# A change to a kernel

A Trainium2 kernel in raw Bass. Each change is traced through the code before it is run; then its result is given, and at the end why.

## The inputs

From the reference program:

~~~python
kernel_name = 'mk_perceiver_d2_seqx_r4_8c0ce6'
~~~

The reference program's inputs, by name, type and shape:

~~~text
x: float32 [2, 256, 256]
ctx_1024: float32 [2, 4096, 256]
mask_1x1xSxS2_ik1: int32 [1, 1, 256, 4096]
L0_xattn_wq: float32 [256, 256]
L0_xattn_wk: float32 [256, 256]
L0_xattn_wv: float32 [256, 256]
L0_xattn_wo: float32 [256, 256]
L0_xattn_rel_bias: float32 [32, 16]
L0_attn_W_in: float32 [256, 1024]
L0_attn_conv_w: float32 [512, 1, 4]
L0_attn_conv_b: float32 [512]
L0_attn_W_x: float32 [512, 33]
L0_attn_A_log: float32 [512, 16]
L0_attn_D_param: float32 [512]
L0_attn_W_out: float32 [512, 256]
L0_ffn_W_r: float32 [256, 256]
L0_ffn_W_k: float32 [256, 256]
L0_ffn_W_v: float32 [256, 256]
L0_ffn_mu_r: float32 [256]
L0_ffn_mu_k: float32 [256]
L1_xattn_Wq: float32 [256, 256]
L1_xattn_bq: float32 [256]
L1_xattn_Wk: float32 [256, 256]
L1_xattn_bk: float32 [256]
L1_xattn_Wv: float32 [256, 256]
L1_xattn_bv: float32 [256]
L1_xattn_Wo: float32 [256, 256]
L1_xattn_bo: float32 [256]
L1_attn_time_decay: float32 [256]
L1_attn_time_first: float32 [256]
L1_attn_key_w: float32 [256, 256]
L1_attn_value_w: float32 [256, 256]
L1_attn_recep_w: float32 [256, 256]
L1_attn_out_w: float32 [256, 256]
L1_ffn_w_gate: float32 [1024, 256]
L1_ffn_w_up: float32 [1024, 256]
L1_ffn_w_down: float32 [256, 1024]
~~~

## The kernel

This version passes the check below. Parts that the changes do not touch are left out, as marked.

~~~python
from contextlib import ExitStack
import numpy as np
import concourse.bass as bass
from concourse import mybir
F32 = mybir.dt.float32
BF16 = mybir.dt.bfloat16
I32 = mybir.dt.int32
ALU = mybir.AluOpType
ACT = mybir.ActivationFunctionType
AX = mybir.AxisListType
B, T, D = 2, 256, 256
S = 4096
H, DH = 16, 16
R = B * T
RT = R // 128
KC = D // 128
CH = 512
NCH = B * S // CH
HG = 4
NG = H // HG
NT = S // 128
QT = NT // 4
VW = DH + 1
ROWS = 6 * DH
KROWS = ROWS + 3
DI = 512
DC = DI // 128
NS = 16
NB = 32
TW = 512
RW = 384
VEC = 640
FI = 1024
FC = FI // 128
MASKED = -1e20
LOWEST = -3.0e38
ROUND = 12582912.0
EPS = 1e-5
UNITS = 2 * HG * (S // CH)
SPREAD = 28
def units_before(i):
    return min(UNITS, -(-UNITS * i // SPREAD))
def unit(u):
    q, r = divmod(u, UNITS // 4)
    hh, r = divmod(r, 4)
    tt, c2 = divmod(r, 2)
    return q, hh, tt, 2 * q + c2
def build(nc, A, out):
    ctx = ExitStack()
    with ctx:
        def sb(name, shape, dt):
            return ctx.enter_context(nc.sbuf_tensor(name, shape, dt))
        sems = {}
        def sem(name):
            if name not in sems:
                sems[name] = ctx.enter_context(nc.semaphore(name))
            return sems[name]
        k_dram = [nc.dram_tensor(f"k_parts{L}", (H, 3 * DH, B * S), BF16, kind="Internal").ap() for L in range(2)]
        v_dram = [nc.dram_tensor(f"v_ones{L}", (NG, 128, B * NT * HG * VW), F32, kind="Internal").ap() for L in range(2)]
        q_dram = [nc.dram_tensor(f"q_parts{L}", (3, H * DH, R), BF16, kind="Internal").ap() for L in range(2)]
        bias_dram = nc.dram_tensor("bias_parts", (H, 3, 2 * VEC), BF16, kind="Internal").ap()
        x = sb("x", [128, RT, D], F32)
        xn = sb("xn", [128, RT, D], F32)
        xnT = sb("xnT", [128, KC, R], F32)
        wo_pad = sb("wo_pad", [128, NG, D], F32)
        identf = sb("identf", [128, 128], F32)
        identb = sb("identb", [128, 128], BF16)
        flipb = sb("flipb", [128, 128], BF16)
        zsel = sb("zsel", [128, HG], F32)
        onesf = sb("onesf", [128, 128], F32)
        bcself = sb("bcself", [96, 32], F32)
        bcsel = sb("bcsel", [96, 32], BF16)
        stats = sb("stats", [128, RT, 6], F32)
        mv = sb("mv", [128, RT, 2], F32)
        vare = sb("vare", [128, RT], F32)
        nhalf = sb("nhalf", [128, RT], F32)
        rstd = sb("rstd", [128, RT], F32)
        mx = sb("mx", [128, 8, 8], F32)
        mneg = sb("mneg", [128, 8], F32)
        mres = sb("mres", [128, 8], F32)
        mparts = sb("mparts", [128, 3, 8], BF16)
        zr = sb("zr", [128, 64], F32)
        cols = sb("cols", [128, 64], F32)
        fsc = sb("fsc", [128, 48], F32)
        acoef = sb("acoef", [128, DC * NS], F32)
        Kz = [sb(f"Kz{b}", [128, HG, S], BF16) for b in range(B)]
        Tz = sb("Tz", [128, H * 3 * TW], BF16)
        Vz = sb("Vz", [128, B, NT * HG * VW], F32)
        Qz = sb("Qz", [128, H * R], BF16)
        Pz = sb("Pz", [128, 8960], F32)
        OT = sb("OT", [128, NG, R], F32)
        PS = ctx.enter_context(nc.psum_tensor("PS", [128, 8, 512], F32))
        K0, K1 = (Kz[b][:, :, :].rearrange("p h s -> p (h s)").bitcast(F32) for b in range(B))
        Vf = Vz[:, :, :].rearrange("p a b -> p (a b)")
        Qf = Qz[:, :].bitcast(F32)
        OTf = OT[:, :, :].rearrange("p g r -> p (g r)")
        junk = Pz[:, 8192:8960].bitcast(BF16).rearrange("p (a n) -> p a n", a=3)
        def probs(i):
            return Pz[:, 1024 * (i % 4):1024 * (i % 4) + 1024]
        def ctxb(s):
            return Pz[:, 1024 * s:1024 * s + 1024].rearrange("p (k s) -> p k s", k=KC)
        def kb(s, half, part):
            o = 2048 + 1536 * s + 256 * (3 * half + part)
            return Pz[:, o:o + 256].bitcast(BF16)
        def kres(half):
            return Pz[:, 5120 + 512 * half:5632 + 512 * half]
        def vb(s):
            return Pz[:, 6144 + 1088 * s:6144 + 1088 * s + 1088].rearrange("p (g w) -> p g w", g=NG)
        def tile3(zone, o, c, n):
            return zone[:, o:o + c * n].rearrange("p (c n) -> p c n", c=c)
        wk = [tile3(Vf, 0, KC, D), tile3(K0, 0, KC, D)]
        wv = [tile3(Vf, 512, KC, D), tile3(K0, 512, KC, D)]
        wq = [tile3(Vf, 1024, KC, D), tile3(Pz, 1536, KC, D)]
        win = tile3(K0, 1536, KC, 2 * DI)
        wx = tile3(K0, 3584, DC, 2 * NS + 1)
        wout = tile3(K0, 3716, DC, D)
        wr = tile3(Pz, 0, KC, D)
        wkey = tile3(Pz, 512, KC, D)
        wval = tile3(Pz, 1024, KC, D)
        relb = Vf[0:NB, 1600:1600 + H]
        onehot = Vf[0:NB, 1664:1664 + 2 * VEC]
        bvec = OTf[0:H, 128:128 + 2 * VEC]
        bres = Vf[0:H, 2944:2944 + 2 * VEC]
        bpart = [z.bitcast(BF16) for z in (OTf[0:H, 1408:1408 + VEC], K1[0:H, 3600:3600 + VEC], bres[:, 0:VEC])]
        bias_rows = Tz[:, 0:HG * 3 * RW].rearrange("p (h n) -> p h n", n=RW)
        bias_cols = Tz[:, HG * 3 * RW:HG * 3 * (RW + TW)].rearrange("p (h n) -> p h n", n=TW)
        qf = [tile3(K1, 0, 2, R), tile3(Pz, 2048, 2, R)]
        qr = [tile3(K1, 1024, 2, R), tile3(Pz, 3072, 2, R)]
        qpart = [[tile3(z, o + 512 * a, 2, R // 2).bitcast(BF16) for a in range(3)] for z, o in ((K1, 2048), (Qf, 0))]
        bo_row = Pz[:, 8640:8896]
        maskall = Tz[:, 0:4 * S]
        masks = Tz[:, 0:2 * S].rearrange("p (t s) -> p t s", t=2)
        maskTs = Tz[:, 2 * S:4 * S].rearrange("p (i t) -> p i t", i=NT)
        gateq = Tz[:, 4 * S:4 * S + KC * FI].rearrange("p (k n) -> p k n", k=KC)
        upq = Tz[:, 4 * S + KC * FI:4 * S + 2 * KC * FI].rearrange("p (k n) -> p k n", k=KC)
        downq = Tz[:, 4 * S + 2 * KC * FI:4 * S + 2 * KC * FI + FC * D].rearrange("p (k n) -> p k n", k=FC)
        maski = [K0[:, 6400:7424].bitcast(I32), K1[:, 7168:8192].bitcast(I32)]
        XW = T + 3
        xin = K1[:, 0:DC * B * XW].rearrange("p (m b t) -> p m b t", m=DC, b=B)
        xc = tile3(K1, 2072, DC, R)
        uu = tile3(K1, 4120, DC, R)
        dt = K1[:, 6168:6680]
        abar = [tile3(Vf, 0, DC, R), tile3(K1, 0, DC, R)]
        dbx = [tile3(Vf, 2048, DC, R), tile3(K1, 2072, DC, R)]
        res = tile3(Qf, 0, DC, R)
        Bc = [Qf[:, 2048:2560], Qf[:, 3072:3584]]
        Cc = [Qf[:, 2560:3072], Qf[:, 3584:4096]]
        tmp = Qf[:, 3072:3584]
        tmp2 = Qf[:, 3584:4096]
        hc = tile3(OTf, 0, DC, R)
        bcp = Tz[0:96, 24064:24576]
        bt32 = Pz[0:32, 8320:8576].bitcast(BF16)
        yg = tile3(K1, 0, DC, R)
        xcd = hc
        ysum = [PS[:, m_, :] for m_ in range(2)] + \
            [Tz[:, 4 * S + 1024 * m_:4 * S + 1024 * m_ + 1024].bitcast(F32) for m_ in range(2)]
        xr = tile3(Vf, 0, KC, R)
        xk = tile3(Vf, 1024, KC, R)
        rg = tile3(Vf, 2048, RT, D)
        ka = tile3(Qf, 0, KC, R)
        kq = tile3(Qf, 1024, KC, R)
        gated = tile3(Qf, 2048, RT, D)
        CB, CD, CW = 0, 4, 8
        CMR, CMK, CNR, CNK = 24, 26, 28, 30
        CBQ, CBK, CBV = 32, 34, 36
        CTD, CTF, CDP = 40, 42, 44
        def col(c):
            return cols[:, c:c + 1]
        block = ctx.enter_context(nc.Block())
        chain = [0]
        def mark(i_):
            chain[0] += 1
            i_.then_inc(sem("dve_chain"), 1)
        def settle(e):
            e.wait_ge(sem("dve_chain"), chain[0])
        def link(e, i_):
            mark(i_)
            settle(e)
        def kv_load(e, L, i, s):
            e.dma_start(ctxb(s), A["ctxT"][bass.ds(2 * i + s, 1)].rearrange("o p k s -> (o p) k s")).then_inc(sem(f"kv_ctx{s}"), 16)
        def kv_load_ahead(e, L, i, s):
            e.wait_ge(sem("kv_vps"), 2 * (2 * i + s + NCH * L + 1))
            kv_load(e, L, i + 1, s)
        def kv_store(e, L, i, s):
            c = 2 * i + s
            for half in range(2):
                e.wait_ge(sem(f"kv_lo{half}"), c + NCH * L + 2)
                for part in range(3):
                    dst = k_dram[L].rearrange("h (a d) s -> h a d s", a=3)[8 * half:8 * half + 8, part, :, bass.ds(c * CH, CH)]
                    e.dma_start(dst, kb(s, half, part)).then_inc(sem(f"kv_kstored{s}"), 16)
            e.wait_ge(sem("kv_vcopied"), 4 * (c + NCH * L) + 6)
            w = 4 * HG * VW
            e.dma_start(v_dram[L].rearrange("g p w -> p g w")[:, :, bass.ds(c * w, w)], vb(s))\
                .then_inc(sem(f"kv_vstored{s}"), 16)
        def kv_pe(e, L, i, s, between=None):
            c = 2 * i + s + NCH * L
            e.wait_ge(sem(f"kv_ctx{s}"), 16 * (i + NCH // 2 * L + 1))
            for half in range(2):
                e.wait_ge(sem(f"kv_res{half}"), c + 1)
# ... lines 200 to 214 left out
        def kv_value_tile(s, half, st):
            t = 2 * half + st
            to = vb(s).rearrange("p g (t h w) -> p g t h w", t=4, w=VW)[:, :, t, :, 0:DH]
            return to, PS[:, 6, st * D:st * D + D].rearrange("p (g h d) -> p g h d", g=NG, d=DH)
        def kv_act(e, L, i, s):
            c = 2 * i + s + NCH * L
            e.wait_ge(sem(f"kv_kstored{s}"), 96 * (i + NCH // 2 * L + 1))
            for half in range(2):
                e.wait_ge(sem(f"kv_kps{half}"), c + 1)
                e.activation(kb(s, half, 0), PS[:, 4 + half, :], ACT.Identity,
                             bias=col(CBK + half) if L else 0.0).then_inc(sem(f"kv_hi{half}"), 1)
                if half == 0:
                    e.wait_ge(sem(f"kv_vstored{s}"), 16 * (i + NCH // 2 * L + 1))
                    e.wait_ge(sem("kv_vps"), 2 * c + 1)
                    for st in range(2):
# ... lines 230 to 234 left out
        def kv_dve(e, L, i, s, between=None):
            c = 2 * i + s + NCH * L
            for half in range(2):
                if between and half == 0:
                    between(0)
                e.wait_ge(sem(f"kv_hi{half}"), c + 1)
# ... lines 241 to 250 left out
                if half == 1:
                    e.wait_ge(sem(f"kv_vstored{s}"), 16 * (i + NCH // 2 * L + 1))
                    e.wait_ge(sem("kv_vps"), 2 * c + 2)
                    for st in range(2):
# ... lines 255 to 258 left out
        def kv_pool(e, L, i, s):
            c = 2 * i + s + NCH * L
            for half in range(2):
                e.wait_ge(sem(f"kv_mid{half}"), c + 1)
                e.tensor_tensor(kb(s, half, 2), kres(half), kb(s, half, 1), ALU.subtract)\
                    .then_inc(sem(f"kv_lo{half}"), 1)
        def kv_begin(e, L):
            for s in range(2):
                v = vb(s).rearrange("p g (t w) -> p g t w", w=VW)
                for g in range(NG):
                    e.memset(v[:, g, :, DH:VW], 1.0).then_inc(sem("kv_ones"), 1)
            e.wait_ge(sem("kv_ones"), 2 * NG * (L + 1))
        def kv_credits(e):
            for half in range(2):
                e.sem_inc(sem(f"kv_res{half}"), 1)
                e.sem_inc(sem(f"kv_lo{half}"), 1)
            e.sem_inc(sem("kv_vcopied"), 2)
            for s in range(2):
                e.sem_inc(sem(f"kv_kstored{s}"), 96)
                e.sem_inc(sem(f"kv_vstored{s}"), 16)
        def ln_dve(e, k, transposed=True):
            for r in range(RT):
                mark(e.bn_stats(stats[:, r, :], x[:, r, :]))
            settle(e)
            for r in range(RT):
                mark(e.bn_aggr(mv[:, r, :], stats[:, r, :]))
            settle(e)
            e.tensor_scalar(vare[:, :], mv[:, :, 1], EPS, None, ALU.add).then_inc(sem("ln_var"), 1)
            e.wait_ge(sem("ln_rstd"), k + 1)
            for r in range(RT):
                e.tensor_scalar(xn[:, r, :], x[:, r, :], mv[:, r, 0:1], rstd[:, r:r + 1], ALU.subtract, ALU.mult)\
                    .then_inc(sem("ln_norm"), 1)
            if transposed:
                e.wait_ge(sem("ln_tps"), 2 * k + 2)
                e.tensor_copy(xnT[:, 1, :], PS[:, 1, :]).then_inc(sem("ln_T"), 1)
        def ln_pool(e, k):
            e.wait_ge(sem("ln_var"), k + 1)
            e.tensor_tensor(rstd[:, :], vare[:, :], nhalf[:, :], ALU.pow).then_inc(sem("ln_rstd"), 1)
        def ln_pe(e, k):
            for c in range(KC):
                for r in range(RT):
                    e.wait_ge(sem("ln_norm"), RT * k + r + 1)
                    m = e.transpose(PS[:, c, r * 128:r * 128 + 128], xn[:, r, c * 128:c * 128 + 128], identf[:, :])
                m.then_inc(sem("ln_tps"), 1)
        def ln_act(e, k):
            e.wait_ge(sem("ln_tps"), 2 * k + 1)
            e.activation(xnT[:, 0, :], PS[:, 0, :], ACT.Identity).then_inc(sem("ln_T"), 1)
        def q_pe(e, L, k):
            e.wait_ge(sem("ln_T"), 2 * (k + 1))
            e.wait_ge(sem(f"ld_wq{L}"), 16)
            for half in range(2):
                for c in range(KC):
                    m = e.matmul(PS[:, 2 + half, :], wq[L][:, c, half * 128:half * 128 + 128], xnT[:, c, :],
                                 start=(c == 0), stop=(c == KC - 1))
                m.then_inc(sem("q_ps"), 1)
        def q_dve(e, L):
            for half in range(2):
                e.wait_ge(sem("q_ps"), 2 * L + half + 1)
                if L == 0:
                    mark(e.tensor_copy(qf[L][:, half, :], PS[:, 2 + half, :]))
                else:
                    mark(e.tensor_scalar(qf[L][:, half, :], PS[:, 2 + half, :], col(CBQ + half), float(DH) ** -0.5,
                                         ALU.add, ALU.mult))
            settle(e)
            e.tensor_copy(qpart[L][0], qf[L]).then_inc(sem("q_part"), 1)
            e.wait_ge(sem("q_part"), 3 * L + 1)
            link(e, e.tensor_tensor(qr[L], qf[L], qpart[L][0], ALU.subtract))
            e.tensor_copy(qpart[L][1], qr[L]).then_inc(sem("q_part"), 1)
            e.wait_ge(sem("q_part"), 3 * L + 2)
            e.tensor_tensor(qpart[L][2], qr[L], qpart[L][1], ALU.subtract).then_inc(sem("q_part"), 1)
        def q_store(e, L):
            for part in range(3):
                e.wait_ge(sem("q_part"), 3 * L + part + 1)
                e.dma_start(q_dram[L][part].rearrange("(h p) r -> p h r", h=2), qpart[L][part])\
                    .then_inc(sem("q_stored"), 16)
        def q_load(e, L):
            e.wait_ge(sem("q_stored"), 3 * 16 * (L + 1))
            for rows, part in enumerate([0, 0, 0, 1, 1, 2]):
                e.dma_start(Qz[DH * rows:DH * rows + DH, :].rearrange("p (h r) -> p h r", h=H),
                            q_dram[L][part].rearrange("(h d) r -> d h r", d=DH)).then_inc(sem("q_loaded"), 16)
        UBANK = (4, 5, 7)
        def at_group(g, scale, more=0):
            return g[0] * scale + (g[1] * scale + more)
        def at_step(L, g, b, scale, more=0):
            return at_group(g, 2 * scale, (2 * NG * L + b) * scale + more)
        def at_load_keys(e, L, g, b, q):
            w = S // 4
            for rows in (3 * DH, 2 * DH, DH):
                r0 = {3: 0, 2: 3, 1: 5}[rows // DH] * DH
                src = k_dram[L][bass.ds(at_group(g, HG), HG), 0:rows, b * S + q * w:b * S + q * w + w]
                e.dma_start(Kz[b][r0:r0 + rows, :, q * w:q * w + w], src.rearrange("h r s -> r h s"))\
                    .then_inc(sem(f"at_k{b}{q}"), 16)
        def at_load_values(e, L, g, b, q):
            w = QT * HG * VW
            o = b * NT * HG * VW + q * w
            src = v_dram[L][bass.ds(at_group(g, 1), 1), :, o:o + w].rearrange("g p w -> (g p) w")
            e.dma_start(Vz[:, b, q * w:q * w + w], src).then_inc(sem(f"at_v{b}{q}"), 16)
        def at_load(e, L, g, b):
            for q in range(4):
                e.wait_ge(sem("at_pv"), at_step(L, g, b, NT, QT * (q + 1) + 4 - 2 * NT))
                at_load_keys(e, L, g, b, q)
                at_load_values(e, L, g, b, q)
        def at_pe_unit(e, L, g, b, u, banks=UBANK):
            q, hh, tt, c = unit(u)
            if u % (UNITS // 4) == 0:
                e.wait_ge(sem(f"at_k{b}{q}"), at_group(g, 48, 48 * (NG * L + 1)))
            bank = banks[u % 3]
            e.wait_ge(sem("at_seen"), at_step(L, g, b, UNITS, u + 1))
            bias = L == 0 and c == 0
            m = e.matmul(PS[:, bank, :], Qz[0:ROWS, bass.ds(at_group(g, 4 * R, hh * R + b * T + tt * 128), 128)],
                         Kz[b][0:ROWS, hh, c * CH:c * CH + CH], start=True, stop=not bias, skip_group_check=bias)
            if bias:
                if b == 0 and u == 0:
                    e.wait_ge(sem("bias_rows"), at_group(g, 16, 16))
                w = (2 + tt) * 128
                for part in range(3):
                    m = e.matmul(PS[:, bank, 0:w], flipb[:, :], bias_rows[:, hh * 3 + part, RW - w:RW],
                                 start=False, stop=(part == 2), skip_group_check=True)
            m.then_inc(sem("at_unit"), 1)
        def at_pe_rows(e, L, g, b):
            e.wait_ge(sem("at_mparts"), at_step(L, g, b, 1, 1))
            for hh in range(HG):
                p0 = 96 - 32 * (hh // 2)
                for tt in range(2):
                    o = (hh % 2) * T + tt * 128
                    m = e.matmul(PS[p0:p0 + 3, 4, o:o + 128], mparts[:, :, 2 * hh + tt], identb[:, :],
                                 start=True, stop=True)
            m.then_inc(sem("at_rows"), 1)
        def at_pe_scores(e, L, g, b, i):
            if L == 0 and b == 0 and i == 0:
                e.wait_ge(sem("bias_cols"), at_group(g, 16, 16))
            if i == 0:
                e.wait_ge(sem("at_qrows"), at_step(L, g, b, 2, 2))
            e.wait_ge(sem("at_exp"), at_step(L, g, b, NT, i + 1))
            for hh in range(HG):
                bank = 2 * (i % 2) + hh // 2
                o = (hh % 2) * T
                if L == 1 and (hh == 0 or hh == 2 and i < 2):
                    e.matmul(PS[:, bank, :].rearrange("p (h t) -> p h t", h=2), identb[:, :],
                             maskTs[:, i:i + 1, :].broadcast_to([128, 2, T]), start=True, stop=False,
                             skip_group_check=True)
                elif L == 1 and hh == 2:
                    e.wait_ge(sem("at_masked"), at_step(0, g, b, NT - 2, i - 1))
                q = Qz[0:KROWS, bass.ds(at_group(g, 4 * R, hh * R + b * T), T)]
                bias = L == 0 and i < 3
                m = e.matmul(PS[:, bank, o:o + T], Kz[b][0:KROWS, hh, i * 128:i * 128 + 128], q,
                             start=(L == 0), stop=not bias, skip_group_check=True)
                if bias:
                    near = 128 if i == 2 else 0
                    for part in range(3):
                        c = 256 - 128 * i
                        m = e.matmul(PS[:, bank, o + near:o + T], flipb[:, :], bias_cols[:, hh * 3 + part, c + near:c + T],
                                     start=False, stop=(part == 2), skip_group_check=True)
            m.then_inc(sem("at_scores"), 1)
        def at_pe_values(e, L, g, b, i):
            if i == 0:
                e.wait_ge(sem("at_ocopied"), at_step(L, g, b, 1, 2))
            if i % QT == 0:
                e.wait_ge(sem(f"at_v{b}{i // QT}"), at_group(g, 16, 16 * (NG * L + 1)))
            e.wait_ge(sem("at_exp"), at_step(L, g, b, NT, i + 3))
            for hh in range(HG):
                o = (i * HG + hh) * VW
                m = e.matmul(PS[32 * hh:32 * hh + VW, 6, 0:T], Vz[:, b, o:o + VW],
                             probs(i)[:, hh * T:hh * T + T], start=(i == 0), stop=(i == NT - 1),
                             skip_group_check=True)
            m.then_inc(sem("at_pv"), 1)
        def at_pe_step(e, L, cur, nxt):
            for i in range(NT):
                if nxt and i == NT - 2:
                    at_pe_rows(e, L, *nxt)
                if i + 1 < NT:
                    at_pe_scores(e, L, *cur, i + 1)
                elif nxt:
                    at_pe_scores(e, L, *nxt, 0)
                if nxt:
                    for u in range(units_before(i), units_before(i + 1)):
                        at_pe_unit(e, L, *nxt, u)
                at_pe_values(e, L, *cur, i)
        def at_dve_unit(e, L, g, b, u, banks=UBANK):
            q, hh, tt, c = unit(u)
            ps = PS[:, banks[u % 3], :]
            e.wait_ge(sem("at_unit"), at_step(L, g, b, UNITS, u + 1))
            to = mx[:, 2 * hh + tt, c:c + 1]
            if L == 0:
                e.tensor_reduce(to, ps, AX.X, ALU.max).then_inc(sem("at_seen"), 1)
            else:
                e.sem_inc(sem("at_turn"), 1)
                e.tensor_tensor_reduce(junk[:, u % 3, :], ps, masks[:, tt, c * CH:c * CH + CH], 1.0, LOWEST,
                                       ALU.add, ALU.max, to).then_inc(sem("at_seen"), 1)
        def at_dve_units(e, L, g, b):
            for u in range(UNITS):
                at_dve_unit(e, L, g, b, u)
            at_dve_top(e, L, g, b)
        def at_dve_top(e, L, g, b):
            e.wait_ge(sem("at_seen"), at_step(L, g, b, UNITS, UNITS + 3))
            e.tensor_reduce(mneg[:, :], mx[:, :, :], AX.X, ALU.max, negate=True).then_inc(sem("at_top"), 1)
            e.wait_ge(sem("at_top"), at_step(L, g, b, 4, 1))
            e.tensor_copy(mparts[:, 0, :], mneg[:, :]).then_inc(sem("at_top"), 1)
            e.wait_ge(sem("at_top"), at_step(L, g, b, 4, 2))
            e.tensor_tensor(mres[:, :], mneg[:, :], mparts[:, 0, :], ALU.subtract).then_inc(sem("at_top"), 1)
            e.wait_ge(sem("at_top"), at_step(L, g, b, 4, 3))
            e.tensor_copy(mparts[:, 1, :], mres[:, :]).then_inc(sem("at_top"), 1)
            e.wait_ge(sem("at_top"), at_step(L, g, b, 4, 4))
            e.tensor_tensor(mparts[:, 2, :], mres[:, :], mparts[:, 1, :], ALU.subtract)\
                .then_inc(sem("at_mparts"), 1)
        def at_act_rows(e, L, g, b):
            e.wait_ge(sem("at_rows"), at_step(L, g, b, 1, 1))
            for k in range(2):
                p0 = 96 - 32 * k
                to = Qz[96:99, bass.ds(at_group(g, 4 * R, 2 * k * R), 2 * R)].rearrange("p (h r) -> p h r", h=2)
                e.activation(to[:, :, b * T:b * T + T], PS[p0:p0 + 3, 4, :].rearrange("p (h t) -> p h t", h=2),
                             ACT.Identity).then_inc(sem("at_qrows"), 1)
        def at_act_out(e, L, g, b):
            e.wait_ge(sem("at_pv"), at_step(L, g, b, NT, NT + 4))
            if L == 1:
                e.wait_ge(sem("wq_done"), 1)
            e.activation(OTf[:, bass.ds(at_group(g, R, b * T), T)], PS[:, 6, 0:T], ACT.Identity)\
                .then_inc(sem("at_ocopied"), 1)
        def at_act_step(e, L, cur, nxt, before):
            for i in range(NT):
                e.wait_ge(sem("at_scores"), at_step(L, *cur, NT, i + 1))
                e.wait_ge(sem("at_pv"), at_step(L, *cur, NT, i + 1))
                e.activation(probs(i), PS[:, 2 * (i % 2):2 * (i % 2) + 2, :].rearrange("p a n -> p (a n)"), ACT.Exp)\
                    .then_inc(sem("at_exp"), 1)
                if L == 1 and i + 2 < NT:
                    e.wait_ge(sem("at_exp"), at_step(L, *cur, NT, i + 3))
                    e.activation(PS[:, 2 * (i % 2) + 1, :].rearrange("p (h t) -> p h t", h=2),
                                 maskTs[:, i + 2:i + 3, :].broadcast_to([128, 2, T]), ACT.Identity)\
                        .then_inc(sem("at_masked"), 1)
                if i == 0 and before:
                    at_act_out(e, L, *before)
                if i == NT // 2 and L == 1 and not nxt:
                    tm_act_decay(e)
                if i == NT - 2 and nxt:
                    at_act_rows(e, L, *nxt)
        def at_begin(e):
            e.sem_inc(sem("at_seen"), 3)
            e.sem_inc(sem("at_exp"), 2)
            e.sem_inc(sem("at_pv"), 4)
            e.sem_inc(sem("at_ocopied"), 2)
        def bias_table(g, more, width):
            of = bias_dram[bass.ds(at_group(g, HG), HG)]
            return bass.AP(of.tensor, of.offset + more, [[1, 128], [2 * VEC, 3 * HG], [1, width]])
        def bias_load_rows(e, g, first=False):
            if not first:
                e.wait_ge(sem("at_seen"), at_step(0, (g[0], g[1] - 1), 1, UNITS, UNITS // 4 + 3))
            e.dma_start(bias_rows, bias_table(g, VEC + 1, RW)).then_inc(sem("bias_rows"), 16)
        def bias_load_cols(e, g, first=False):
            if not first:
                e.wait_ge(sem("at_scores"), at_step(0, (g[0], g[1] - 1), 1, NT, 3))
            e.dma_start(bias_cols, bias_table(g, 0, TW)).then_inc(sem("bias_cols"), 16)
        def at_load_all(e, L):
            with e.Fori(1, NG) as g:
                if L == 0:
                    bias_load_rows(e, (g, 0))
                at_load(e, L, (g, 0), 0)
                if L == 0:
                    bias_load_cols(e, (g, 0))
                at_load(e, L, (g, 0), 1)
        def at_pe(e, L):
            e.wait_ge(sem("q_loaded"), 6 * 16 * (L + 1))
            if L == 1:
                for u in range(UNITS):
                    at_pe_unit(e, L, (0, 0), 0, u)
            at_pe_rows(e, L, (0, 0), 0)
            e.wait_ge(sem("at_ones"), B * HG * (L + 1))
            at_pe_scores(e, L, (0, 0), 0, 0)
            with e.Fori(0, NG - 1) as g:
                at_pe_step(e, L, ((g, 0), 0), ((g, 0), 1))
                at_pe_step(e, L, ((g, 0), 1), ((g, 1), 0))
            last = (0, NG - 1)
            at_pe_step(e, L, (last, 0), (last, 1))
            at_pe_step(e, L, (last, 1), None)
        def at_dve(e, L):
            if L == 0:
                at_dve_top(e, L, (0, 0), 0)
                at_dve_units(e, L, (0, 0), 1)
            with e.Fori(1 - L, NG) as g:
                at_dve_units(e, L, (g, 0), 0)
                at_dve_units(e, L, (g, 0), 1)
        EARLY = (0, 1, 2)
        def early_units(do, e, i, s, cuts):
            def between(place):
                for k in range(*cuts[place:place + 2]):
                    do(e, 0, (0, 0), 0, UNITS // 4 * (i - 4) + 8 * s + k, EARLY)
            return between
        def at_act_ones(e, b, hh):
            e.activation(Kz[b][ROWS:KROWS, hh, :], onesf[ROWS:KROWS, 0:1].broadcast_to([3, S]), ACT.Identity)\
                .then_inc(sem("at_ones"), 1)
        def at_act(e, L):
            if L == 1:
                e.wait_ge(sem("rows_proj"), PROJ["ssm"] + RT)
                e.wait_ge(sem("mask_done"), 16)
                for hh in range(HG):
                    for b in range(B):
                        at_act_ones(e, b, hh)
            at_act_rows(e, L, (0, 0), 0)
            at_act_step(e, L, ((0, 0), 0), ((0, 0), 1), None)
            with e.Fori(1, NG) as g:
                at_act_step(e, L, ((g, -1), 1), ((g, 0), 0), ((g, -1), 0))
                at_act_step(e, L, ((g, 0), 0), ((g, 0), 1), ((g, -1), 1))
            last = (0, NG - 1)
            at_act_step(e, L, (last, 1), None, (last, 0))
            at_act_out(e, L, last, 1)
        zwide = Qf[:, 0:64 * 32]
        def fin_pe(e, L):
            e.wait_ge(sem("at_ocopied"), 2 * NG * (L + 1) + 2)
            e.wait_ge(sem("ld_small"), 16 * 7)
            for g in range(NG):
                for r in range(RT):
                    o = (g * RT + r) * HG
                    m = e.matmul(PS[:, 0, o:o + HG], OT[:, g, r * 128:r * 128 + 128], zsel[:, :], start=True, stop=True)
            m.then_inc(sem("fin_z"), 1)
            e.wait_ge(sem("fin_zwide"), L + 1)
            for g in range(NG):
                for r in range(RT):
                    o = (g * RT + r) * 128
                    m = e.matmul(PS[:, 1 + g, r * 128:r * 128 + 128], zwide[:, o:o + 128], identf[:, :], start=True, stop=True)
                m.then_inc(sem("fin_zb"), 1)
            e.wait_ge(sem("fin_o"), NG * (L + 1))
            e.wait_ge(sem(f"ld_wo{L}"), 64)
            for r in range(RT):
                for g in range(NG):
                    m = e.matmul(PS[:, 5 + 2 * (r // 2), (r % 2) * D:(r % 2) * D + D], OT[:, g, r * 128:r * 128 + 128],
                                 wo_pad[:, g, :], start=(g == 0), stop=(g == NG - 1))
                m.then_inc(sem("fin_proj"), 1)
        def fin_dve(e, L):
            e.wait_ge(sem("fin_z"), L + 1)
            link(e, e.reciprocal(zr[:, :], PS[:, 0, 0:64]))
            e.tensor_copy(zwide.rearrange("p (a m) -> p a m", m=32), zr[:, :].unsqueeze(2).broadcast_to([128, 64, 32]))\
                .then_inc(sem("fin_zwide"), 1)
            for g in range(NG):
                e.wait_ge(sem("fin_zb"), NG * L + g + 1)
                i_ = e.tensor_tensor(OT[:, g, :], OT[:, g, :], PS[:, 1 + g, :], ALU.mult)
                if L == 0:
                    i_.then_inc(sem("fin_o"), 1)
                else:
                    link(e, i_)
                    e.tensor_scalar(OT[:, g, :], OT[:, g, :], col(CBV + g), None, ALU.add).then_inc(sem("fin_o"), 1)
            for rr in range(RT // 2):
                e.wait_ge(sem("fin_proj"), RT * L + 2 * rr + 2)
                xx = x[:, 2 * rr:2 * rr + 2, :]
                mark(e.tensor_tensor(xx, xx, PS[:, 5 + 2 * rr, :].rearrange("p (r d) -> p r d", r=2), ALU.add))
            settle(e)
        PROJ = {"ssm": 0, "mix": RT, "tm": 2 * RT}
        def proj_pe(e, lhs, w, n):
            for r in range(RT):
                for m_ in range(n):
                    m = e.matmul(PS[:, 2 + r // 2, (r % 2) * D:(r % 2) * D + D], lhs(m_, r), w[:, m_, :],
                                 start=(m_ == 0), stop=(m_ == n - 1))
                m.then_inc(sem("rows_proj"), 1)
        def proj_dve(e, name):
            for rr in range(RT // 2):
                e.wait_ge(sem("rows_proj"), PROJ[name] + 2 * rr + 2)
                xx = x[:, 2 * rr:2 * rr + 2, :]
                mark(e.tensor_tensor(xx, xx, PS[:, 2 + rr, :].rearrange("p (r d) -> p r d", r=2), ALU.add))
            settle(e)
        def ssm_slots(e, slot):
            with e.Fori(0, NS // 2 - 1) as i:
                slot(i, 0)
                slot(i, 1)
            slot(NS // 2 - 1, 0)
            slot(NS // 2 - 1, 1, more=False)
        def ssm_pe(e):
            e.wait_ge(sem("ln_T"), 4)
            e.wait_ge(sem("ld_mid"), 16 * 5)
            for m_ in range(2 * DC):
                if m_ >= 4:
                    e.wait_ge(sem("ssm_xr"), m_ - 3)
                for k in range(KC):
                    m = e.matmul(PS[:, (2 + m_) % 4, :], win[:, k, m_ * 128:m_ * 128 + 128], xnT[:, k, :],
                                 start=(k == 0), stop=(k == KC - 1))
                m.then_inc(sem("ssm_in"), 1)
            e.wait_ge(sem("ssm_xr"), 2 * DC)
            e.wait_ge(sem("ssm_xc"), DC)
            for k in range(DC):
                m = e.matmul(PS[:, 2, :], wx[:, k, 0:1].broadcast_to([128, 128]), xc[:, k, :],
                             start=(k == 0), stop=(k == DC - 1))
            m.then_inc(sem("ssm_zps"), 1)
            for k in range(DC):
                m = e.matmul(PS[0:2 * NS, 3, :], wx[:, k, 1:1 + 2 * NS], xc[:, k, :],
                             start=(k == 0), stop=(k == DC - 1))
            m.then_inc(sem("ssm_bcps"), 1)
            e.wait_ge(sem("ssm_dt"), 1)
            e.wait_ge(sem("ssm_bcp"), 3)
            e.wait_ge(sem("c_dve"), 2)
            for m_ in range(2):
                e.wait_ge(sem("ssm_xcd"), m_ + 1)
                e.matmul(PS[:, m_, :], identf[:, :], xcd[:, m_, :], start=True, stop=False,
                         skip_group_check=True).then_inc(sem(f"ssm_hfree{m_}"), 1)
            def state(n, j):
                e.wait_ge(sem("ssm_bccopied"), 2 * n + j + 1)
                e.matmul(PS[:, 7, :], bcsel[0:96, bass.ds(n + NS * j, 1)].broadcast_to([96, 128]), bcp,
                         start=True, stop=True).then_inc(sem("ssm_bc"), 1)
            def y_sum(n):
                for m_ in range(2):
                    e.wait_ge(sem(f"ssm_hc{m_}"), n + 3)
                    e.matmul(PS[:, m_, :], identf[:, :], hc[:, m_, :], start=False, stop=True,
                             skip_group_check=True).then_inc(sem(f"ssm_hfree{m_}"), 1)
            def slot(i, s, more=True):
                if more:
                    state(2 * i + s + 1, 0)
                kv_pe(e, 1, i, s)
                if more:
                    state(2 * i + s + 1, 1)
                y_sum(2 * i + s)
            state(0, 0)
            state(0, 1)
            ssm_slots(e, slot)
            e.wait_ge(sem("ssm_yg"), DC)
            proj_pe(e, lambda m_, r: yg[:, m_, r * 128:r * 128 + 128], wout, DC)
        def ssm_act(e):
            for m_ in range(2 * DC):
                e.wait_ge(sem("ssm_in"), m_ + 1)
                bank = (2 + m_) % 4
                if m_ < DC:
                    e.activation(xin[:, m_, :, 3:XW], PS[:, bank, :].rearrange("p (b t) -> p b t", b=B),
# ... lines 676 to 689 left out
            def b_exps(n, s):
                e.wait_ge(sem("ssm_bc"), 2 * n + 1)
                e.wait_ge(sem("ssm_bfree"), 4 * (n + 1))
                e.activation(Bc[s], PS[:, 7, :], ACT.Identity).then_inc(sem("ssm_bccopied"), 1)
                for m_ in range(DC):
                    e.wait_ge(sem(f"ssm_scan{m_}"), n + 1)
                    e.activation(abar[s][:, m_, :], dt, ACT.Exp, scale=acoef[:, bass.ds(n * DC + m_, 1)])\
                        .then_inc(sem(f"ssm_abar{m_}"), 1)
            def c_copy(n, s):
                e.wait_ge(sem("ssm_bc"), 2 * n + 2)
                for m_ in range(DC):
                    e.wait_ge(sem(f"ssm_hc{m_}"), n + 1)
                e.activation(Cc[s], PS[:, 7, :], ACT.Identity).then_inc(sem("ssm_bccopied"), 1)
            def slot(i, s, more=True):
                if more:
                    b_exps(2 * i + s + 1, 1 - s)
                kv_act(e, 1, i, s)
                if more:
                    c_copy(2 * i + s + 1, 1 - s)
# ... lines 709 to 720 left out
            def inputs(n, s):
                for m_ in range(DC):
                    e.wait_ge(sem("ssm_bccopied"), 2 * n + 2)
                    e.wait_ge(sem(f"ssm_hc{m_}"), n + 1)
                    e.tensor_tensor(dbx[s][:, m_, :], uu[:, m_, :], Bc[s], ALU.mult).then_inc(sem("ssm_bfree"), 1)
            def slot(i, s, more=True):
                if more:
                    inputs(2 * i + s + 1, 1 - s)
                kv_pool(e, 1, i, s)
                e.wait_ge(sem("ssm_hc3"), 2 * i + s + 3)
                e.tensor_tensor(ysum[3], ysum[3], hc[:, 3, :], ALU.add).then_inc(sem("ssm_hfree3"), 1)
# ... lines 732 to 768 left out
            def scans(n, s):
                for m_ in range(DC):
                    e.wait_ge(sem(f"ssm_abar{m_}"), n + 1)
                    e.wait_ge(sem("ssm_bfree"), 4 * (n + 2) + m_ + 1)
                    for b in range(B):
                        bt = slice(b * T, b * T + T)
                        i_ = e.tensor_tensor_scan(dbx[s][:, m_, bt], abar[s][:, m_, bt], dbx[s][:, m_, bt], 0.0,
                                                  ALU.mult, ALU.add)
                    i_.then_inc(sem(f"ssm_scan{m_}"), 1)
            def outputs(n, s):
                for m_ in range(DC):
                    e.wait_ge(sem(f"ssm_scan{m_}"), n + 3)
                    e.wait_ge(sem("ssm_bccopied"), 2 * n + 3)
                    e.wait_ge(sem(f"ssm_hfree{m_}"), n + 1)
                    e.tensor_tensor(hc[:, m_, :], dbx[s][:, m_, :], Cc[s], ALU.mult).then_inc(sem(f"ssm_hc{m_}"), 1)
            def slot(i, s, more=True):
                work = {0: scans, 1: outputs}
                kv_dve(e, 1, i, s, lambda place: work[place](2 * i + s, s) if place in work else None)
                e.wait_ge(sem("ssm_hc2"), 2 * i + s + 3)
                e.wait_ge(sem("ssm_hfree2"), 2 * i + s + 1)
                e.tensor_tensor(ysum[2], ysum[2], hc[:, 2, :], ALU.add).then_inc(sem("ssm_hfree2"), 1)
                mask_dve(e, i, s)
# ... lines 791 to 795 left out
        def mask_load(e, i, s):
            e.dma_start(maski[s], A["mask_pieces"][bass.ds(2 * i + s, 1)].rearrange("o p n -> (o p) n"))\
                .then_inc(sem(f"mask_ld{s}"), 16)
        def mask_load_ahead(e, i, s):
            e.wait_ge(sem("mask_done"), 2 * i + s + 1)
            mask_load(e, i + 1, s)
        def mask_dve(e, i, s):
            e.wait_ge(sem(f"mask_ld{s}"), 16 * (i + 1))
            e.tensor_scalar(maskall[:, bass.ds((2 * i + s) * 1024, 1024)], maski[s], 0.0, MASKED,
                            ALU.is_equal, ALU.mult).then_inc(sem("mask_done"), 1)
# ... lines 806 to 827 left out
        def mix_pe(e):
            e.wait_ge(sem("ld_mix"), 16 * 4)
            e.wait_ge(sem("mix_x"), 2 * KC)
            for m_ in range(2):
# ... lines 832 to 834 left out
                m.then_inc(sem("mix_k"), 1)
            e.wait_ge(sem("kv_res1"), 2 * NCH + 1)
            e.wait_ge(sem("ssm_bccopied"), 2 * NS + 1)
            for r in range(RT):
# ... lines 839 to 844 left out
        def mix_act(e):
            for m_ in range(2):
                e.wait_ge(sem("mix_k"), m_ + 1)
                e.activation(kq[:, m_, :], PS[:, m_, :], ACT.Relu).then_inc(sem("mix_relu"), 1)
            for rr in range(RT // 2):
                e.wait_ge(sem("mix_rps"), 2 * rr + 2)
                e.activation(rg[:, 2 * rr:2 * rr + 2, :], PS[:, (5, 7)[rr], :].rearrange("p (r d) -> p r d", r=2),
                             ACT.Sigmoid).then_inc(sem("mix_r"), 1)
# ... lines 853 to 855 left out
        AW = T + 1
# ... lines 857 to 869 left out
        def fb(t):
            return t.unsqueeze(1).broadcast_to([128, B, T])
        def v3(t):
            return t.rearrange("p (b t) -> p b t", b=B)
        def tm_dve_decay(e):
            def step(i_):
                link(e, i_)
            e.wait_ge(sem("at_pv"), NT * (4 * NG - 1) + 4)
            step(e.memset(zeros, 0.0))
            for c in range(KC):
# ... lines 880 to 897 left out
        def tm_act_decay(e):
            e.wait_ge(sem("tm_exponents"), 1)
            for t in (e1, e2, e1b, e2b):
                f = t.rearrange("p c t -> p (c t)")
                e.activation(f, f, ACT.Exp).then_inc(sem("tm_factors"), 1)
        def tm_pe(e):
            e.wait_ge(sem("ln_T"), 10)
            e.wait_ge(sem("ld_tm"), 48)
            for w, bank, name in ((wval1, 2, "tm_v"), (wrec1, 4, "tm_r")):
                for m_ in range(2):
                    for c in range(KC):
                        m = e.matmul(PS[:, bank + m_, :], w[:, c, m_ * 128:m_ * 128 + 128], xnT[:, c, :],
                                     start=(c == 0), stop=(c == KC - 1))
                    m.then_inc(sem(name), 1)
            e.wait_ge(sem("tm_w"), 2)
            proj_pe(e, lambda m_, r: t1[:, m_, r * 128:r * 128 + 128], wout1, KC)
        def tm_act(e):
            for m_ in range(2):
                e.wait_ge(sem("tm_r"), m_ + 1)
                e.activation(rs[:, m_, :], PS[:, 4 + m_, :], ACT.Sigmoid).then_inc(sem("tm_rs"), 1)
# ... lines 918 to 942 left out
        WQ = [("w_down", downq), ("w_gate", gateq), ("w_up", upq)]
        wsum, wmean, wscale = fsc[:, 0:3], fsc[:, 3:6], fsc[:, 6:9]
        def wq_load(e, j):
            e.dma_start(wst[j], A[WQ[j][0]]).then_inc(sem(f"wq_ld{j}"), 16)
        def wq_act(e):
            for j in range(3):
                e.wait_ge(sem(f"wq_ld{j}"), 16)
                to = WQ[j][1].rearrange("p k n -> p (k n)")
                e.activation(to, wst[j], ACT.Abs, accum_out=wsum[:, j:j + 1]).then_inc(sem("wq_sum"), 1)
        def wq_pool(e):
            for j in range(3):
                e.wait_ge(sem("wq_scale"), j + 1)
                w = wst[j]
                e.tensor_scalar(w, w, wscale[:, j:j + 1], ROUND, ALU.mult, ALU.add).then_inc(sem("wq_round"), 1)
                e.wait_ge(sem("wq_round"), 2 * j + 1)
                e.tensor_scalar(w, w, -ROUND, 1.0, ALU.add, ALU.mult).then_inc(sem("wq_round"), 1)
                e.wait_ge(sem("wq_round"), 2 * j + 2)
                e.tensor_scalar(WQ[j][1].rearrange("p k n -> p (k n)"), w, 1.0, -1.0, ALU.min, ALU.max)\
                    .then_inc(sem("wq_done"), 1)
        def wq_pe(e, j):
            e.wait_ge(sem("wq_sum"), j + 1)
            e.wait_ge(sem("kv_vcopied"), 8 * NCH + 2)
            e.wait_ge(sem("c_pool"), 3)
            e.matmul(PS[:, 6, 256 + j:257 + j], onesf[:, :], wsum[:, j:j + 1], start=True, stop=True)\
                .then_inc(sem("wq_ps"), 1)
        def wq_dve(e, j):
            e.wait_ge(sem("wq_ps"), 3)
            e.tensor_scalar(wmean[:, j:j + 1], PS[:, 6, 256 + j:257 + j], 1.0 / (D * FI), EPS, ALU.mult, ALU.max)\
                .then_inc(sem("dve_chain"), 1)
            chain[0] += 1
            settle(e)
            e.reciprocal(wscale[:, j:j + 1], wmean[:, j:j + 1]).then_inc(sem("wq_scale"), 1)
# ... lines 975 to 986 left out
            def step(i_):
                link(e, i_)
            def scales(v, am, rs_, iv):
                step(e.tensor_reduce(am, v, AX.X, ALU.max, apply_absolute_value=True))
                step(e.tensor_scalar(am, am, EPS, None, ALU.max))
                step(e.reciprocal(rs_, am))
                step(e.tensor_scalar(rs_, rs_, 127.0, None, ALU.mult))
                step(e.tensor_scalar(iv, am, 1.0 / 127.0, None, ALU.mult))
# ... lines 995 to 1006 left out
            def product(r):
                s = r % 2
                e.wait_ge(sem("ff_up"), r + 1)
                e.wait_ge(sem("ff_silu"), r + 1)
                e.scalar_tensor_tensor(out=hf[r], in0=PS[:, 4 * s + 2:4 * s + 4, :].rearrange("p a n -> p (a n)"),
                                       scalar=usc[:, r:r + 1], in1=hf[r], op0=ALU.mult, op1=ALU.mult)\
                    .then_inc(sem("ff_h"), 1)
            def rounded(r):
                e.wait_ge(sem("ff_h"), r + 1)
                scales(hf[r], ham, hrs, hiv)
                step(e.tensor_scalar(dsc[:, r:r + 1], hiv, wmean[:, 0:1], None, ALU.mult))
                if r >= 1:
                    e.wait_ge(sem("ff_quant"), r + 1)
                step(e.tensor_scalar(ha, hf[r], hrs, ROUND, ALU.mult, ALU.add))
                e.tensor_scalar(ha, ha, ROUND + 127.0, ROUND - 128.0, ALU.min, ALU.max).then_inc(sem("ff_clip"), 1)
# ... lines 1022 to 1033 left out
        def ff_dve_out(e, r):
            s = r % 2
            e.wait_ge(sem("ff_down"), r + 1)
            e.scalar_tensor_tensor(out=y[:, r, :], in0=PS[:, 4 * s + 1, 0:D], scalar=dsc[:, r:r + 1], in1=x[:, r, :],
                                   op0=ALU.mult, op1=ALU.add).then_inc(sem("ff_y"), 1)
# ... lines 1039 to 1046 left out
            def up(r):
                s = r % 2
                if r >= 2:
                    e.wait_ge(sem("ff_h"), r - 1)
                for w, o, name in ((gateq, 0, "ff_gate"), (upq, 2, "ff_up")):
                    for h in range(2):
                        for k in range(KC):
                            m = e.matmul(PS[:, 4 * s + o + h, :], xqT[:, k, r * 128:r * 128 + 128],
                                         w[:, k, h * 512:h * 512 + 512], start=(k == 0), stop=(k == KC - 1))
                    m.then_inc(sem(name), 1)
# ... lines 1057 to 1079 left out
            def hidden(r):
                e.wait_ge(sem("ff_clip"), r + 2)
                if r >= 2:
                    e.wait_ge(sem("ff_htps"), r - 1)
                e.activation(hq[r % 2], ha, ACT.Identity, bias=minus_round).then_inc(sem("ff_quant"), 1)
            e.wait_ge(sem("ff_scales"), 1)
            def silu(r):
                s = r % 2
                e.wait_ge(sem("ff_gate"), r + 1)
                e.activation(hf[r], PS[:, 4 * s:4 * s + 2, :].rearrange("p a n -> p (a n)"), ACT.Silu,
                             scale=gsc[:, r:r + 1]).then_inc(sem("ff_silu"), 1)
# ... lines 1091 to 1105 left out
        def _(sp):
            sp.dma_start(x[:, :, :], A["x"]).then_inc(sem("ld_x"), 16)
            kv_load(sp, 0, 0, 0)
            kv_load(sp, 0, 0, 1)
            for i in range(NCH // 2):
                if i == 2:
                    q_load(sp, 0)
# ... lines 1113 to 1115 left out
                if i >= 2:
                    for s in range(2):
                        sp.wait_ge(sem(f"kv_kstored{s}"), 96 * i)
                    at_load_keys(sp, 0, (0, 0), (i - 2) // 4, (i - 2) % 4)
                if i == 4:
                    bias_load_cols(sp, (0, 0), first=True)
                for s in range(2):
                    if i < NCH // 2 - 1:
                        kv_load_ahead(sp, 0, i, s)
                    kv_store(sp, 0, i, s)
# ... lines 1126 to 1131 left out
            for s in range(2):
                sp.wait_ge(sem(f"kv_kstored{s}"), 96 * 9)
                sp.wait_ge(sem(f"kv_vstored{s}"), 16 * 9)
            for q in range(2):
                at_load_values(sp, 0, (0, 0), 0, q)
# ... lines 1137 to 1139 left out
            at_load_all(sp, 0)
            sp.wait_ge(sem("at_pv"), NT * (2 * NG - 1) + 4)
            for name, to in (("wk1", wk[1]), ("wv1", wv[1]), ("win", win), ("wx", wx), ("wout", wout)):
                sp.dma_start(to, A[name]).then_inc(sem("ld_mid"), 16)
# ... lines 1144 to 1158 left out
            for s in range(2):
                sp.wait_ge(sem(f"kv_kstored{s}"), 96 * 17)
                sp.wait_ge(sem(f"kv_vstored{s}"), 16 * 17)
            for name, to in (("wkey", wkey), ("wr", wr), ("wval", wval), ("bo", bo_row)):
                sp.dma_start(to, A[name]).then_inc(sem("ld_mix"), 16)
# ... lines 1164 to 1177 left out
            at_load_all(sp, 1)
            sp.wait_ge(sem("at_pv"), NT * (4 * NG - 1) + 4)
            for name, to in (("tm_val", wval1), ("tm_rec", wrec1), ("tm_out", wout1)):
                sp.dma_start(to, A[name]).then_inc(sem("ld_tm"), 16)
# ... lines 1182 to 1186 left out
        def _(pool):
# ... lines 1188 to 1194 left out
            ln_pool(pool, 0)
            with pool.Fori(0, NCH // 2) as i:
                for s in range(2):
                    kv_pool(pool, 0, i, s)
# ... lines 1199 to 1246 left out
        def _(dve):
# ... lines 1248 to 1278 left out
            dve.tensor_scalar(acoef[:, :], acoef[:, :], -1.0, None, ALU.mult).then_inc(sem("c_dve"), 1)
            dve.wait_ge(sem("kv_vcopied"), 4 * NCH + 2)
            dve.memset(PS[:, 6, 0:T], 0.0).then_inc(sem("at_zero"), 1)
            at_dve(dve, 0)
# ... lines 1283 to 1293 left out
            for j in range(3):
                wq_dve(dve, j)
            dve.wait_ge(sem("kv_vcopied"), 8 * NCH + 2)
            dve.memset(PS[:, 6, 0:T], 0.0).then_inc(sem("at_zero"), 1)
            at_dve(dve, 1)
# ... lines 1299 to 1305 left out
        def _(pe):
# ... lines 1307 to 1324 left out
            for i in range(4, 8):
                for s in range(2):
                    kv_pe(pe, 0, i, s, early_units(at_pe_unit, pe, i, s, (0, 2, 4, 6, 8)))
            pe.wait_ge(sem("at_zero"), 1)
            pe.wait_ge(sem("kv_res0"), NCH + 1)
            pe.wait_ge(sem("kv_res1"), NCH + 1)
            at_pe(pe, 0)
            fin_pe(pe, 0)
# ... lines 1333 to 1347 left out
def bias_buckets():
    n = np.arange(VEC)
    rel = (3 * 128 - 1) - n
    nb = NB // 2
    exact = nb // 2
    rp = np.abs(rel)
    far = np.log(np.maximum(rp, 1).astype(np.float32) / np.float32(exact)) / np.float32(np.log(128 / exact))
    large = np.minimum(exact + (far * np.float32(nb - exact)).astype(np.int32), nb - 1)
    return (rel > 0) * nb + np.where(rp < exact, rp, large)
def kernel(**inputs):
# ... lines 1358 to 1362 left out
    def halves(w, n):
        return w.reshape(n, 128, -1).transpose(1, 0, 2)
    def column(v, n):
        return v.reshape(n, 128).T
    def padded_bv(v):
        o = _np.zeros((4, 32, NG), _np.float32)
        o[:, 0:DH, :] = v.reshape(NG, HG, DH).transpose(1, 2, 0)
        return o.reshape(128, NG)
    def heads(w):
        return w.reshape(NG, HG, DH, D).transpose(1, 2, 0, 3)
# ... lines 1373 to 1381 left out
    mask_ts = mask.reshape(2, 128, S).transpose(1, 0, 2).reshape(128, 8, 1024)
    mask_st = mask.T.reshape(NT, 128, T).transpose(1, 0, 2).reshape(128, 8, 1024)
    buckets = bias_buckets()
    onehot = (_np.concatenate([buckets, buckets[::-1]])[None, :] == _np.arange(NB)[:, None]).astype(_np.float32)
    zsel = _np.zeros((128, HG), _np.float32)
    zsel[_np.arange(HG) * 32 + DH, _np.arange(HG)] = 1.0
    arrays = {
        "x": a["x"].reshape(RT, 128, D).transpose(1, 0, 2),
        "ctxT": a["ctx_1024"].reshape(NCH, CH, KC, 128).transpose(0, 3, 2, 1),
        "mask_pieces": _np.concatenate([mask_ts, mask_st], 1).transpose(1, 0, 2),
        "cols": cols,
# ... lines 1393 to 1395 left out
        "bcsel": _np.tile(_np.eye(32, dtype=_np.float32), (3, 1)),
# ... lines 1397 to 1413 left out
    for name, v in arrays.items():
        v = _np.ascontiguousarray(v)
        given[f"in_{name}"] = v
        aps[name] = nc.dram_tensor(f"in_{name}", v.shape, _mybir.dt.from_np(v.dtype), kind="ExternalInput").ap()
    out = nc.dram_tensor("out_rows", (RT, 128, D), _mybir.dt.float32, kind="ExternalOutput").ap()
# ... lines 1419 to 1423 left out
~~~

## The check

Each version is built for the chip and then run in the instruction-level simulator with its race detector on. The run must end, and the outputs must be finite and agree with the reference within bounds. A version can fail by a data race, a semaphore race, a deadlock, NaN or inf, wrong values, a read of memory that it has not written, or a refusal by the build. The simulator fills memory that was never written with NaN and refuses most reads of bytes that still belong to an earlier tile.

## Change 1, to the kernel above

~~~diff
--- before.py
+++ after.py
@@ -37,7 +37,7 @@
 ROUND = 12582912.0
 EPS = 1e-5
 UNITS = 2 * HG * (S // CH)
-SPREAD = 28
+SPREAD = 26
 def units_before(i):
     return min(UNITS, -(-UNITS * i // SPREAD))
 def unit(u):
@@ -422,18 +422,24 @@
                              probs(i)[:, hh * T:hh * T + T], start=(i == 0), stop=(i == NT - 1),
                              skip_group_check=True)
             m.then_inc(sem("at_pv"), 1)
+        def at_pe_units(e, L, nxt, i):
+            if nxt:
+                for u in range(units_before(i), units_before(i + 1)):
+                    at_pe_unit(e, L, *nxt, u)
         def at_pe_step(e, L, cur, nxt):
-            for i in range(NT):
-                if nxt and i == NT - 2:
+            for i in range(0, NT - 2, 2):
+                for j in range(2):
+                    at_pe_scores(e, L, *cur, i + 2 + j)
+                    at_pe_units(e, L, nxt, i + j)
+                if nxt and i == NT - 4:
                     at_pe_rows(e, L, *nxt)
-                if i + 1 < NT:
-                    at_pe_scores(e, L, *cur, i + 1)
-                elif nxt:
-                    at_pe_scores(e, L, *nxt, 0)
-                if nxt:
-                    for u in range(units_before(i), units_before(i + 1)):
-                        at_pe_unit(e, L, *nxt, u)
-                at_pe_values(e, L, *cur, i)
+                for j in range(2):
+                    at_pe_values(e, L, *cur, i + j)
+            at_pe_values(e, L, *cur, NT - 2)
+            if nxt:
+                for j in range(2):
+                    at_pe_scores(e, L, *nxt, j)
+            at_pe_values(e, L, *cur, NT - 1)
         def at_dve_unit(e, L, g, b, u, banks=UBANK):
             q, hh, tt, c = unit(u)
             ps = PS[:, banks[u % 3], :]
@@ -522,7 +528,8 @@
                     at_pe_unit(e, L, (0, 0), 0, u)
             at_pe_rows(e, L, (0, 0), 0)
             e.wait_ge(sem("at_ones"), B * HG * (L + 1))
-            at_pe_scores(e, L, (0, 0), 0, 0)
+            for j in range(2):
+                at_pe_scores(e, L, (0, 0), 0, j)
             with e.Fori(0, NG - 1) as g:
                 at_pe_step(e, L, ((g, 0), 0), ((g, 0), 1))
                 at_pe_step(e, L, ((g, 0), 1), ((g, 1), 0))
~~~

### Trace

1. Hunks in order.
 - `SPREAD = 26`: `units_before` only, so how the 64 units (UNITS = 2*4*8) are dealt over the trips of a step.
 - `at_pe_units` and `at_pe_step`: TensorE order of `at_pe_scores` (banks 0-3), `at_pe_unit` (4, 5, 7), `at_pe_rows` (4) and `at_pe_values` (6). Semaphores, among others: `at_scores`, `at_exp`, `at_masked`, `at_unit`, `at_seen`, `at_rows`, `at_qrows`, `at_pv`, `at_ocopied`.
 - `at_pe`: `at_pe_scores` for i = 0 and 1 before the loop.

2. Coverage, NT = 32. `range(0, 30, 2)` gives i = 0..28. Trip 0 issues scores 2, units(0), scores 3, units(1), values 0, 1. Trip 28 issues scores 30, 31, then rows, then values 28, 29. The tail issues values 30, scores nxt 0 and 1, values 31. Scores 0 and 1 come from the preceding tail, or from `at_pe` for the first step. Each index occurs once and in ascending order, so `at_scores` and `at_pv` still count the same tiles. With `nxt` None, units, rows and tail scores drop out.

3. Units: does every one get issued before rows? `units_before(25)` = ceil(1600/26) = 62 and `units_before(26)` = 64. So units(25), in trip 24, issues the last ones; trips 26 and 28 are empty. Rows follow in trip 28. Unit u waits `at_seen` at UNITS*step + u + 1; three credits make that units up to u-3 read, which from u = 1 on includes the former tenant of `banks[u % 3]`. The count is independent of SPREAD, and closes it for those units.

4. Can scores overwrite a bank that exp still reads? Scores i waits `at_exp` at NT*step + i + 1; with two credits, exps 0..i-2 are done. Trip 0: scores 2 (banks 0, 1) waits for exp 0, scores 3 (banks 2, 3) for exp 1. Trip 28: scores 31 waits for exp 29. Tail: scores nxt 0 asks for NT*(step+1)+1, hence exp 30 of the current step, and scores nxt 1 asks for exp 31. Each is the last reader of its two banks.

5. Does running two ahead close a wait cycle? Exp i waits `at_pv` at NT*step + i + 1, with four credits: values i-4 done. In trip i, scores i+3 needs exp i+1, which needs scores i+1 (previous trip) and values i-3 (trip i-4, which does values i-4 and i-3). For i = 2: scores 5 needs exp 3, which needs scores 3 and values -1, a tile of the previous step issued in its tail. For i = 28: scores 31 needs exp 29, then values 25, issued in trip 24. All are earlier on the TensorE queue.

6. The tail is the tightest place: scores nxt 1 sits in front of values 31. Exp 31 needs scores 31 (trip 28) and values 27 (trip 26), so it does not need values 31. Scores nxt 0 also waits `at_qrows`. ScalarE runs exp 30, `at_act_rows`, exp 31; `at_act_rows` waits `at_rows`, issued in trip 28 ahead of values 28. Rows itself waits `at_mparts`, which VectorE reaches after the 64 units, none of which wait on ScalarE. No cycle forms.

7. Step boundary on ScalarE: exp nxt 0, then (L = 1) its masked write, then `at_act_out` of the old step waiting for all 32 values, then exp nxt 1. TensorE's trip 0 stops at scores 3 until exp 1, which waits on values 31; that was issued before trip 0. Values nxt 0 waits `at_ocopied` at step + 2 with two credits, so bank 6 has been copied before its `start=(i == 0)` write.

8. Probability slots: exp i writes slot i % 4, last read by values i-4, and `at_pv` covers precisely that. Values i waits `at_exp` at i + 3, so exp i is complete. Pairing the values changes neither count.

9. L = 1 masks: scores i >= 2 at hh 2 waits `at_masked` at (NT-2)*step + i - 1, so masked writes 0..i-2 are complete. ScalarE issues masked i just after exp i, waiting on exp i first. Scores 3 thus waits masked 1, after exp 1, which is reachable. Those matmuls use `start=False` over ScalarE data: the PSUM page of the Trainium skill says the bits ignore ScalarE writes and add where set. The i < 2 identity matmul with `start=True` covers all 512 columns and sets them; in the tail, scores nxt 1 renews them on bank 3 after exp 31. No later `start=True` touches banks 1 or 3 before scores 31, so the addition holds.

10. Bank 4: could rows at trip 28 meet a VectorE read? Unit 63 uses 63 % 3 = 0, bank 4, but `at_mparts` follows every `at_seen` through `at_dve_top`. The next step's unit 0 also writes bank 4 after ScalarE reads rows. It is issued after scores nxt 0, whose `at_qrows` at 2*step + 2 means both row copies finished. Closed by that wait. The copies write Qz rows 96:99 in nxt's own columns, which the current step's remaining scores do not read.

11. Loads into Kz and Vz: quarter q of a buffer is overwritten after `at_pv` counts values 8q+7 of the step two before. Values 7 come in trip 6, after scores 8 and 9; scores 0..7 precede it on TensorE, whose matmuls complete in order per the Trainium skill's TensorE page. Scores ahead only make the reads earlier. Tail scores read quarter 0 of nxt's buffer, whose `at_k` the units have already awaited.

12. Bias tables, L = 0. `bias_load_cols` waits for three score tiles of step (g-1, 1); tiles 0..2 are the only users of `bias_cols`, so its overwrite is safe. Scores (g, 0) tile 0 waits for `bias_cols`, and tile 1 follows it. The loader before that waits only for values of step (g-1, 0), which are finished. `bias_rows` is read only in units 0..15 of a step, the count `UNITS // 4 + 3` awaits.

13. Start of `at_pe`: scores 1 asks `at_exp` >= NT*step + 2, met by the two credits (and by all earlier exps for L = 1). Banks 2, 3: bank 2 was an EARLY unit bank, released before `at_mparts`, which rows wait on. The q matmuls' banks 2, 3 were read by `q_dve` before the `q_loaded` wait. Previously this tile was the next TensorE work anyway, with no wait between. Qz, keys and ones are covered by the waits ahead.

14. End: the last step issues values 30, 31. `fin_pe` waits all `at_ocopied`, which follow every value and exp, so banks 0-4 are free. Loads keyed on `at_pv` at NT*(2*NG-1)+4 or NT*(4*NG-1)+4 still mean all b = 0 work is over; the early scores (last, 1) read Kz[1]. Parts of `tm_dve_decay` and the place of `at_begin` are left out; the diff alters none of them.

15. Weighing: no fault was found in counts, order or banks. The riskiest new access is scores nxt 1 onto banks 2, 3 ahead of values 31; it is closed by `e.wait_ge(sem("at_exp"), at_step(L, g, b, NT, i + 1))`, which means exp 31, itself needing only values 27. The forecast is that the version passes.

Verdict before the run: it passes the check (chance of passing: 92 in 100).

### Result

The version failed with a data race.

~~~text
RaceCondition: Single-core race (core 0)
WRITE(Pz) without proper synchronization with prior op READ(Pz) that updates kv_kstored0 to 784, but this WRITE only waited on kv_kstored0 >= 768. The prior op is SDMA packets on HWDGE queue of SP (qSPDynamicHW) engines 0,1,2,3,4,5,6,7 (#147 on engine 0).
Prior Instruction I-276 :  SP DMACopy wait:S[kv_lo0]>=16 out=[dt.bfloat16@k_parts0_set+7168:[[393216, 8], [8192, 16], [1, 512]]] in=[dt.bfloat16@Pz_set+4096:[[17920, 128], [1, 1], [1, 512]]] queue=qSPDynamicHW mode=Copy oob_is_err=True cce_op=AluOpType.bypass single_packet=False ant_dge_precooked=False  update:S[kv_kstored0]+=16
Current Instruction I-1865 : ACT Activation wait:S[at_pv]>=3 out=[dt.float32@Pz_set+2048:[[8960, 128], [1, 1024]]] in=[dt.float32@PS_set:[[4096, 128], [1, 1024]], 0, 1, 0] func=ActivationFunctionType.Exp  update:S[at_exp]++1
~~~

## Trying a fix

The write waits `at_pv` >= 3, so it is exp 2 of the first L = 0 step, into `Pz[:, 2048:3072]`. The read waits `kv_lo0` >= 16, so it is the c = 14 store of `kb(0, 0, 0)`, at float 2048 of `Pz`. With the credit of 96 and seven groups of six stores, `kv_kstored0` is 768 before it and 784 after; ScalarE's last wait asked only 768. Previously scores 2 followed values 0, which need `at_v00`, loaded after SP waits 96*9 on both slots. `at_pe_scores(e, L, *cur, i + 2 + j)` now precedes those values, so the order is lost. Exp 3 covers 3072:4096, parts of both slots. ScalarE must therefore await 864 on both semaphores before exp 2; waiting there spares exps 0 and 1, which use other bytes, and keeps the new TensorE order.

~~~diff
--- before.py
+++ after.py
@@ -485,4 +485,7 @@
                 e.wait_ge(sem("at_scores"), at_step(L, *cur, NT, i + 1))
                 e.wait_ge(sem("at_pv"), at_step(L, *cur, NT, i + 1))
+                if L == 0 and i == 2 and not before:
+                    for s in range(2):
+                        e.wait_ge(sem(f"kv_kstored{s}"), 96 * 9)
                 e.activation(probs(i), PS[:, 2 * (i % 2):2 * (i % 2) + 2, :].rearrange("p a n -> p (a n)"), ACT.Exp)\
                     .then_inc(sem("at_exp"), 1)
~~~

Both slots reach 864 only when all 48 stores of each have landed, so exps 2 and 3 follow every read of the key parts. SP issues those stores without needing any attention result, so no cycle is expected. Later increments belong to L = 1 and follow ScalarE's own later `kv_act`. At L = 1 the `q_dve` work already reuses those bytes before scores. The remaining risk is another order that the value loads supplied through left-out lines. Chance of passing: 88 in 100.

The patched version passed the check.

The passing run confirms that order; the patched version was not run on a chip. The patch cures the fault and keeps the new TensorE order. "on both semaphores before exp 2" asks too much: exp 2 ends below slot 1's bytes, so `kv_kstored1` could wait until exp 3, and that overlap is given up. "without needing any attention result" is false: `kv_pe` carries early units that wait `at_seen`; none needs an exp. The start of `at_act` would also serve.

## Why change 1 failed

The deciding rule, from the Trainium skill's DMA page, is that only the full completion count says a DMA has finished. Before the change these bytes were protected through another engine: TensorE's wait on `at_v00`, inside the first values, stood ahead of scores 2 and 3, which exps 2 and 3 wait on. A chip could be harmed: exp may overwrite key parts before the DMA reads them. Whether timing would expose it was not run.

The trace in hindsight. Step 8 went wrong: "exp i writes slot i % 4, last read by values i-4, and `at_pv` covers precisely that." That holds only after four tiles. On the first trips at L = 0 the previous reader of slots 2 and 3 is the `kv_store` DMA, because `kb` lies at `2048 + 1536 * s + ...` in the same Pz. The credits in `at_begin` let `at_pv` pass without any values.

Step 13 looked at the start of `at_pe` for banks, Qz, keys and ones, but not for Pz. Step 2 recorded scores 2 and 3 ahead of values 0, and step 5 weighed running ahead only for a wait cycle; neither asked what the first values' own wait had been ordering. Step 15 therefore took scores nxt 1 for the riskiest new access, where it was exp 2 of the first step. The unit split at 62 and 64 and the reach of the `at_exp` and `at_masked` waits hold.

To carry over. When a producer is moved ahead of an instruction on its queue, list each wait that instruction carries and ask which later accesses were ordered only through it. For a slot's first use, name the previous phase's last readers and writers of the aliased bytes, since a wait that the credits alone meet orders nothing there when the credits were given before those accesses.
